# A change to a kernel

A Trainium2 kernel in Tile for eight cores. Each change is traced through the code before it is run; then its result is given, and at the end why.

## The inputs

From the reference program:

~~~python
kernel_name = 'mk_hybrid_d1_jaxref_r8_16f0fa'
~~~

The reference program's inputs, by name, type and shape, before any split over the cores:

~~~text
L0_attn_a_x: bfloat16 [8, 512, 128]
L0_attn_a_in_proj_w: bfloat16 [512, 128]
L0_attn_a_sel_proj_w: bfloat16 [2072, 128]
L0_attn_a_out_proj_w: bfloat16 [128, 512]
L0_attn_a_A_log: bfloat16 [8]
L0_attn_a_dt_bias: bfloat16 [8]
L0_attn_a_rms_weight: bfloat16 [512]
L0_attn_b_in_proj_w: bfloat16 [384, 128]
L0_attn_b_in_proj_b: bfloat16 [384]
L0_attn_b_out_proj_w: bfloat16 [128, 128]
L0_attn_b_out_proj_b: bfloat16 [128]
L0_ffn_weight: bfloat16 [128, 128]
L0_ffn_alpha: bfloat16 [1]
L0_ffn_bias: bfloat16 [128]
~~~

## The kernel

This version passes the check below.

~~~python
import math
import concourse.tile as tile
from concourse import mybir
F32 = mybir.dt.float32
BF16 = mybir.dt.bfloat16
AF = mybir.ActivationFunctionType
OP = mybir.AluOpType
AX = mybir.AxisListType
MM = OP.mult
NPE = 2
LAG = 3
def input_shard_spec() -> dict[str, tuple]:
    return {"L0_attn_a_x": (("core_a", "core_b", "hbm"), None, None)}
def kernel(tc: tile.TileContext, ins: dict, outs: list) -> None:
    nc = tc.nc
    V, S, G, T, Y = nc.vector, nc.scalar, nc.gpsimd, nc.tensor, nc.sync
    out = outs[0]
    x = ins["L0_attn_a_x"]
    win = ins["L0_attn_a_in_proj_w"]
    wsel = ins["L0_attn_a_sel_proj_w"]
    wout = ins["L0_attn_a_out_proj_w"]
    with (
        tc.sbuf_pool(name="sb", bufs=1) as sb,
        tc.sbuf_pool(name="wk", bufs=3) as wk,
        tc.psum_pool(name="pA", bufs=1) as pA,
        tc.psum_pool(name="pF", bufs=1) as pF,
        tc.psum_pool(name="pB", bufs=2) as pB,
        tc.psum_pool(name="pC", bufs=2) as pC,
        tc.psum_pool(name="pD", bufs=2) as pD,
    ):
        def ps(pool, shape, dtype=F32, name="p"):
            return pool.tile(shape, dtype, name=name, tag="p")
        S.preload_act_table_set("natural_log_exp_and_others")
        xa = sb.tile([128, 4, 128], BF16, name="xa")
        Y.dma_start(out=xa[:], in_=x[0].rearrange("(c p) d -> p c d", p=128))
        ws_n = sb.tile([24, 128], BF16, name="ws_n")
        Y.dma_start(out=ws_n[:], in_=wsel[2048:2072, :])
        wf_n = sb.tile([128, 128], BF16, name="wf_n")
        Y.dma_start(out=wf_n[:], in_=ins["L0_ffn_weight"][:, :])
        dtb = sb.tile([128, 8], BF16, name="dtb")
        G.dma_start(out=dtb[:], in_=ins["L0_attn_a_dt_bias"][:].partition_broadcast(128))
        alog = sb.tile([128, 8], BF16, name="alog")
        G.dma_start(out=alog[:], in_=ins["L0_attn_a_A_log"][:].partition_broadcast(128))
        wu_n = sb.tile([128, 4, 128], BF16, name="wu_n")
        Y.dma_start(out=wu_n[:], in_=win.rearrange("(p b) d -> p b d", b=4))
        wc = sb.tile([128, 4, 2, 128], BF16, name="wc")
        wb = sb.tile([128, 4, 2, 128], BF16, name="wb")
        for hh in range(2):
            pr = slice(hh * 64, hh * 64 + 64)
            Y.dma_start(out=wc[pr], in_=wsel[1024:2048, :].rearrange("(g k i j) d -> k i g j d", k=2, i=64, j=2)[hh])
            Y.dma_start(out=wb[pr], in_=wsel[0:1024, :].rearrange("(g k i j) d -> k i g j d", k=2, i=64, j=2)[hh])
        wo_n = sb.tile([128, 4, 128], BF16, name="wo_n")
        Y.dma_start(out=wo_n[:], in_=wout.rearrange("o (b p) -> o b p", p=128))
        xr = sb.tile([128, 4, 128], BF16, name="xr")
        Y.dma_start(out=xr[:], in_=x[0].rearrange("(p c) d -> p c d", c=4))
        rmsw = sb.tile([128, 512], BF16, name="rmsw")
        Y.dma_start(out=rmsw[:], in_=ins["L0_attn_a_rms_weight"][:].partition_broadcast(128))
        vecs = sb.tile([4, 128], BF16, name="vecs")
        Y.dma_start(out=vecs[0:3], in_=ins["L0_attn_b_in_proj_b"].rearrange("(a b) -> a b", b=128))
        Y.dma_start(out=vecs[3:4], in_=ins["L0_attn_b_out_proj_b"].rearrange("(a b) -> a b", b=128))
        alpha = sb.tile([128, 1], BF16, name="alpha")
        Y.dma_start(out=alpha[:], in_=ins["L0_ffn_alpha"][:].partition_broadcast(128))
        fbias = sb.tile([128, 128], BF16, name="fbias")
        Y.dma_start(out=fbias[:], in_=ins["L0_ffn_bias"][:].partition_broadcast(128))
        bo_b = sb.tile([128, 128], BF16, name="bo_b")
        Y.dma_start(out=bo_b[:], in_=ins["L0_attn_b_out_proj_b"][:].partition_broadcast(128))
        wqkv_n = sb.tile([128, 3, 128], BF16, name="wqkv_n")
        Y.dma_start(out=wqkv_n[:], in_=ins["L0_attn_b_in_proj_w"].rearrange("(b p) d -> p b d", b=3))
        wbo_n = sb.tile([128, 128], BF16, name="wbo_n")
        Y.dma_start(out=wbo_n[:], in_=ins["L0_attn_b_out_proj_w"][:, :])
        onesb = sb.tile([128, 128], BF16, name="onesb")
        V.memset(onesb[:], 1.0)
        eps5 = sb.tile([128, 1], F32, name="eps5")
        V.memset(eps5[:], 1e-5)
        eps6 = sb.tile([128, 1], F32, name="eps6")
        V.memset(eps6[:], 1e-6)
        toff = sb.tile([128, 2, 32], F32, name="toff")
        V.memset(toff[:, 0], 0.0)
        V.memset(toff[:, 1], 0.25)
        TTa = sb.tile([128, 4, 128], BF16, name="TTa")
        V.memset(TTa[:], 0.0)
        TTb = sb.tile([128, 4, 128], BF16, name="TTb")
        V.memset(TTb[:], 0.0)
        idb = sb.tile([128, 128], BF16, name="idb")
        G.affine_select(out=idb[:], in_=onesb[:], pattern=[[-1, 128]], compare_op=OP.is_equal,
                        fill=0.0, base=0, channel_multiplier=1)
        tri = sb.tile([128, 128], BF16, name="tri")
        G.affine_select(out=tri[:], in_=onesb[:], pattern=[[1, 128]], compare_op=OP.is_ge,
                        fill=0.0, base=0, channel_multiplier=-1)
        sh1 = sb.tile([128, 128], BF16, name="sh1")
        G.affine_select(out=sh1[:], in_=onesb[:], pattern=[[-1, 128]], compare_op=OP.is_equal,
                        fill=0.0, base=-1, channel_multiplier=1)
        sh2 = sb.tile([128, 128], BF16, name="sh2")
        G.affine_select(out=sh2[:], in_=onesb[:], pattern=[[-1, 128]], compare_op=OP.is_equal,
                        fill=0.0, base=127, channel_multiplier=128)
        um = sb.tile([128, 128], BF16, name="um")
        zerob = sb.tile([128, 128], BF16, name="zerob")
        V.memset(zerob[:], 0.0)
        G.affine_select(out=um[:], in_=zerob[:], pattern=[[1, 128]], compare_op=OP.is_ge,
                        fill=-30000.0, base=0, channel_multiplier=-1)
        blk0 = sb.tile([128, 16], BF16, name="blk0")
        G.affine_select(out=blk0[:], in_=onesb[:, 0:16], pattern=[[-8, 16]], compare_op=OP.is_ge,
                        fill=0.0, base=0, channel_multiplier=1)
        blk = sb.tile([128, 16], BF16, name="blk")
        G.affine_select(out=blk[:], in_=blk0[:], pattern=[[8, 16]], compare_op=OP.is_ge,
                        fill=0.0, base=7, channel_multiplier=-1)
        oht = sb.tile([128, 8], BF16, name="oht")
        V.tensor_tensor(out=oht[:], in0=idb[:, 0:8], in1=idb[:, 8:16], op=OP.add)
        ohd = sb.tile([128, 8], BF16, name="ohd")
        V.tensor_copy(ohd[:, 0:1], oht[:, 0:1])
        V.tensor_tensor(out=ohd[:, 1:8], in0=oht[:, 1:8], in1=oht[:, 0:7], op=OP.subtract)
        def ln_stats(src):
            st = wk.tile([128, 4, 6], F32, name="bnst")
            mv = wk.tile([128, 4, 2], F32, name="bnmv")
            for c in range(4):
                V.bn_stats(out=st[:, c], in_=src[:, c])
            for c in range(4):
                V.bn_aggr(out=mv[:, c], in_=st[:, c])
            lnv = wk.tile([128, 4], F32, name="lnv")
            S.activation(lnv[:], mv[:, :, 1], AF.Ln, bias=eps5[:])
            rs = wk.tile([128, 4], F32, name="rs")
            S.activation(rs[:], lnv[:], AF.Exp, scale=-0.5)
            return mv, rs
        def layernorm(src, dst):
            mv, rs = ln_stats(src)
            nm = wk.tile([128, 4], F32, name="nm")
            V.scalar_tensor_tensor(out=nm[:], in0=mv[:, :, 0], scalar=-1.0, in1=rs[:], op0=MM, op1=MM)
            for c in range(4):
                if c < 2:
                    V.tensor_scalar(out=dst[:, c], in0=src[:, c], scalar1=mv[:, c, 0:1],
                                    scalar2=rs[:, c:c + 1], op0=OP.subtract, op1=MM)
                else:
                    S.activation(dst[:, c], src[:, c], AF.Identity, bias=nm[:, c:c + 1], scale=rs[:, c:c + 1])
        def transpose4(src, pool):
            p = ps(pool, [128, 4, 128], BF16)
            for c in range(4):
                T.transpose(p[:, c], src[:, c], idb[:])
            return p
        def sm(name, shape=(128, 4, 8), dt=F32):
            return sb.tile(list(shape), dt, name=name)
        bc8 = lambda t: t[:].unsqueeze(1).to_broadcast([128, 4, 8])
        WT = {k: sb.tile([128, 8, 3, 64], BF16, name=f"WT{k}") for k in "cb"}
        def wevac(k, p, j, eng):
            o = WT[k][:, :, 1 + j].rearrange("d (g k) i -> d g k i", k=2)
            (S.copy if eng is S else V.tensor_copy)(o, p[:, :, j].rearrange("d g (k i) -> d g k i", k=2))
        def wtrans(k, src, eng):
            p = ps(pB, [128, 4, 2, 128], BF16)
            for g in range(4):
                for j in range(2):
                    T.transpose(p[:, g, j], src[:, g, j], idb[:])
            if eng is not None:
                for j in range(2):
                    wevac(k, p, j, eng)
            return p
        def wneg(k):
            V.tensor_scalar(out=WT[k][:, :, 0], in0=WT[k][:, :, 2], scalar1=-1.0, scalar2=None, op0=MM)
        u = sb.tile([128, 4, 512], BF16, name="u")
        wuT = sb.tile([128, 4, 128], BF16, name="wuT")
        def uproj(c, eng):
            p = ps(pC, [128, 512])
            T.matmul(p[:], zT[:, c], wuT[:].rearrange("d b (h r) -> d r b h", h=8), start=True, stop=True)
            (S.copy if eng is S else V.tensor_copy)(u[:, c], p[:])
        wos = sb.tile([128, 4, 128], BF16, name="wos")
        wbo_p = sb.tile([128, 8, 16], BF16, name="wbo_p")
        onesf = sb.tile([128, 128], F32, name="onesf")
        G.memset(onesf[:], 1.0)
        aw = sb.tile([128, 128], F32, name="aw")
        asum = sb.tile([128, 1], F32, name="asum")
        tn = sb.tile([128, 2, 128], BF16, name="tn")
        tern = sb.tile([128, 128], F32, name="tern")
        ternc = sb.tile([128, 128], BF16, name="ternc")
        thr = sb.tile([128, 2], F32, name="thr")
        tm = sb.tile([128, 1], F32, name="tm")
        alphaf = sb.tile([128, 1], F32, name="alphaf")
        wall = sb.tile([128, 8, 128], BF16, name="wall")
        wboT = sb.tile([128, 2, 128], BF16, name="wboT")
        vecT = sb.tile([128, 4], F32, name="vecT")
        bvb = sb.tile([128, 1], BF16, name="bvb")
        bof = sb.tile([128, 128], F32, name="bof")
        woT = wall[:, 0:4]
        wtT = wall[:, 4]
        wqkvF = wall[:, 5:8].rearrange("d b p -> d (b p)")
        wvT = wall[:, 7].rearrange("p (h d) -> p d h", d=8)
        fb4 = lambda: fbias[:].unsqueeze(1).to_broadcast([128, 4, 128])
        def weights_a():
            V.tensor_reduce(out=tm[:], in_=tern[:], axis=AX.X, op=OP.add)
            V.tensor_copy(alphaf[:], alpha[:])
            V.tensor_scalar(out=tm[:], in0=tm[:], scalar1=1.0 / 128.0, scalar2=None, op0=MM)
            V.tensor_scalar(out=ternc[:], in0=tern[:], scalar1=tm[:], scalar2=alphaf[:], op0=OP.subtract, op1=MM)
        def weights_b():
            p = ps(pD, [128, 8, 128], BF16)
            for b in range(4):
                T.transpose(p[:, b], wos[:, b], idb[:])
            T.transpose(p[:, 4], ternc[:], idb[:])
            for b in range(3):
                T.transpose(p[:, 5 + b], wqkv_n[:, b], idb[:])
            V.tensor_copy(wall[:], p[:])
        def weights_c():
            p = ps(pD, [128, 4, 128], BF16)
            T.transpose(p[:, 0], wbo_n[:], idb[:])
            T.transpose(p[:, 1], wbo_p[:].rearrange("p d h -> p (d h)"), idb[:])
            T.transpose(p[:, 2, 0:4], vecs[:], idb[0:4, 0:4])
            V.tensor_copy(wboT[:], p[:, 0:2])
            V.tensor_copy(vecT[:], p[:, 2, 0:4])
            V.tensor_copy(bvb[:], p[:, 2, 2:3])
        def weights_d():
            p = ps(pD, [128, 128])
            T.matmul(p[:], bvb[:].to_broadcast([128, 128]), wboT[:, 0], start=True, stop=True)
            V.tensor_tensor(out=bof[:], in0=p[:], in1=bo_b[:], op=OP.add)
        def warm(n):
            p = ps(pF, [128, 4, 128])
            for _ in range(n):
                T.matmul(p[:], zerob[:], um[:].unsqueeze(1).to_broadcast([128, 4, 128]), start=True, stop=True)
        ET = mybir.EngineType
        region = tc.manual_schedule(engines={ET.PE, ET.DVE, ET.Activation, ET.Pool})
        region.__enter__()
        wsT = sb.tile([128, 24], BF16, name="wsT")
        p = ps(pD, [128, 24], BF16)
        T.transpose(p[:], ws_n[:], idb[0:24, 0:24])
        S.copy(wsT[:], p[:])
        pE = ps(pA, [128, 4, 128], name="pE")
        pu = transpose4(wu_n, pC)
        T.matmul(pE[:], idb[:], um[:].unsqueeze(1).to_broadcast([128, 4, 128]), start=True, stop=False,
                 skip_group_check=True)
        z1 = sb.tile([128, 4, 128], BF16, name="z1")
        layernorm(xa, z1)
        zT = sb.tile([128, 4, 128], BF16, name="zT")
        p = ps(pD, [128, 4, 128], BF16)
        for c in (0, 2, 1, 3):
            T.transpose(p[:, c], z1[:, c], idb[:])
        V.tensor_copy(zT[:], p[:])
        S.copy(wuT[:], pu[:])
        aneg = sm("aneg", (128, 8))
        S.activation(aneg[:], alog[:], AF.Exp)
        S.activation(aw[:], wf_n[:], AF.Abs, accum_out=asum[:])
        psc = ps(pD, [128, 4, 24])
        for c in range(4):
            T.matmul(psc[:, c], zT[:, c], wsT[:], start=True, stop=True)
        ex = sm("ex", (128, 2, 4, 8))
        a0 = sm("a0")
        V.tensor_tensor(out=a0[:], in0=psc[:, :, 0:8], in1=bc8(dtb), op=OP.add)
        V.tensor_scalar(out=ex[:, 1], in0=psc[:, :, 8:16], scalar1=-1.0, scalar2=80.0, op0=MM, op1=OP.min)
        V.scalar_tensor_tensor(out=ex[:, 0], in0=a0[:], scalar=-1.0, in1=a0[:], op0=MM, op1=OP.min)
        ee = sm("ee", (128, 2, 4, 8))
        S.activation(ee[:], ex[:], AF.Exp)
        l1 = sm("l1")
        S.activation(l1[:], ee[:, 0], AF.Ln, bias=1.0)
        S.preload_act_table_set("trig_and_small")
        pth = ps(pF, [128, 1])
        T.matmul(pth[:], onesf[:], asum[:], start=True, stop=True)
        V.tensor_scalar(out=thr[:, 0:1], in0=pth[:], scalar1=1.0 / 16384.0, scalar2=0.7, op0=MM, op1=MM)
        V.tensor_scalar(out=thr[:, 1:2], in0=pth[:], scalar1=-1.0 / 16384.0, scalar2=0.7, op0=MM, op1=MM)
        G.tensor_scalar(out=tn[:, 0], in0=wf_n[:], scalar1=thr[:, 0:1], scalar2=None, op0=OP.is_gt)
        G.tensor_scalar(out=tn[:, 1], in0=wf_n[:], scalar1=thr[:, 1:2], scalar2=None, op0=OP.is_lt)
        G.tensor_tensor(out=tern[:], in0=tn[:, 0], in1=tn[:, 1], op=OP.subtract)
        G.tensor_tensor(out=wos[:], in0=wo_n[:], in1=rmsw[:].rearrange("p (b q) -> p b q", b=4), op=MM)
        G.tensor_copy(wbo_p[:], wbo_n[:].rearrange("p (h d) -> p d h", d=8))
        uproj(0, V)
        wtrans("c", wc, S)
        pwb = wtrans("b", wb, None)
        warm(1)
        lam = sm("lam")
        V.tensor_scalar(out=lam[:], in0=ee[:, 1], scalar1=1.0, scalar2=None, op0=OP.add)
        vv = sm("vv", (128, 3, 4, 8))
        vh = sm("vh", (128, 2, 3, 4, 8), BF16)
        V.scalar_tensor_tensor(out=vv[:, 0], in0=a0[:], scalar=0.0, in1=l1[:], op0=OP.max, op1=OP.add)
        V.tensor_tensor(out=vv[:, 1], in0=vv[:, 0], in1=psc[:, :, 16:24], op=MM)
        V.tensor_copy(vh[:, 0, 0:2], vv[:, 0:2])
        V.tensor_tensor(out=vh[:, 1, 0:2], in0=vv[:, 0:2], in1=vh[:, 0, 0:2], op=OP.subtract)
        V.reciprocal(out=lam[:], in_=lam[:])
        pcum = ps(pD, [128, 2, 4, 8])
        for k in range(2):
            T.matmul(pcum[:], tri[:], vh[:, k, 0:2], start=(k == 0), stop=False, skip_group_check=True)
            for j in range(1, 4):
                T.matmul(pcum[:, 1, j:4], onesb[:], vh[:, k, 1, 0:4 - j], start=False,
                         stop=(j == 3 and k == 1), skip_group_check=True)
        warm(3)
        MAGIC = 12582912.0
        ya = sm("ya", (128, 2, 32))
        V.scalar_tensor_tensor(out=ya[:], in0=pcum[:, 1].rearrange("p c h -> p (c h)").unsqueeze(1).to_broadcast([128, 2, 32]),
                               scalar=1.0 / (2.0 * math.pi), in1=toff[:], op0=MM, op1=OP.add)
        kk = sm("kk", (128, 2, 32))
        V.tensor_scalar(out=kk[:], in0=ya[:], scalar1=MAGIC, scalar2=MAGIC, op0=OP.add, op1=OP.subtract)
        V.tensor_tensor(out=ya[:], in0=ya[:], in1=kk[:], op=OP.subtract)
        S.activation(TTa[:, :, 0:16].rearrange("p c (k h) -> p k c h", k=2),
                     ya[:].rearrange("p k (c h) -> p k c h", c=4), AF.Sin, scale=6.283185)
        S.preload_act_table_set("natural_log_exp_and_others")
        cumA = sm("cumA")
        V.scalar_tensor_tensor(out=cumA[:], in0=pcum[:, 0], scalar=-1.0, in1=bc8(aneg), op0=MM, op1=MM)
        gam = sm("gam")
        V.tensor_tensor(out=gam[:], in0=lam[:], in1=vv[:, 0], op=MM)
        V.tensor_copy(TTb[:, :, 0:8], cumA[:])
        V.tensor_tensor(out=vv[:, 2], in0=vv[:, 0], in1=gam[:], op=OP.subtract)
        V.tensor_tensor(out=TTb[:, :, 8:16], in0=cumA[:], in1=TTb[:, :, 0:8], op=OP.subtract)
        V.tensor_copy(vh[:, 0, 2], vv[:, 2])
        wevac("b", pwb, 0, V)
        p = transpose4(TTa, pD)
        TRa = sb.tile([128, 4, 128], BF16, name="TRa")
        V.tensor_copy(TRa[:], p[:])
        V.tensor_tensor(out=vh[:, 1, 2], in0=vv[:, 2], in1=vh[:, 0, 2], op=OP.subtract)
        wneg("c")
        wevac("b", pwb, 1, V)
        wneg("b")
        tdr = nc.dram_tensor("trig_rows", [16, 512], BF16)
        Y.dma_start(out=tdr[:, :], in_=TRa[0:16].rearrange("p c t -> p (c t)"))
        trig = sb.tile([128, 8, 2, 512], BF16, name="trig")
        for h in range(NPE, 8):
            Y.dma_start(out=trig[:, h], in_=tdr[:, :].rearrange("(k h) t -> h k t", k=2)[h].partition_broadcast(128))
        p = transpose4(TTb, pD)
        TRb = sb.tile([128, 4, 128], BF16, name="TRb")
        S.copy(TRb[:], p[:])
        bcasts = {}
        def trigb(h, k):
            p = ps(pC, [128, 4, 128])
            T.matmul(p[:], idb[:, k * 8 + h:k * 8 + h + 1].to_broadcast([128, 128]), TRa[:],
                     start=True, stop=True)
            bcasts[h, k] = p
        trigb(0, 1)
        trigb(0, 0)
        ptot = ps(pD, [128, 2, 4, 8])
        for k in range(2):
            T.matmul(ptot[:, 0], onesb[:], vh[:, k, 0], start=(k == 0), stop=False, skip_group_check=True)
        for k in range(2):
            T.matmul(ptot[:, 1], sh1[:], vh[:, k, 2], start=False, stop=False, skip_group_check=True)
            T.matmul(ptot[:, 1, 0:3], sh2[:], vh[:, k, 2, 1:4], start=False, stop=(k == 1), skip_group_check=True)
        warm(2)
        zz0 = wk.tile([128, 2, 4, 128], BF16, name="zz")
        V.tensor_tensor(out=zz0[:, 1], in0=zT[:], in1=bcasts[0, 1][:], op=MM)
        ww = sm("ww")
        V.tensor_tensor(out=ww[:], in0=gam[:], in1=ptot[:, 1], op=OP.add)
        dec = sm("dec", (128, 3, 4, 8))
        V.scalar_tensor_tensor(out=dec[:, 2], in0=ptot[:, 0], scalar=-1.0, in1=bc8(aneg), op0=MM, op1=MM)
        V.tensor_scalar(out=ww[:], in0=ww[:], scalar1=1e-18, scalar2=None, op0=OP.max)
        lw = sm("lw")
        S.activation(lw[:], ww[:], AF.Ln)
        V.tensor_tensor(out=zz0[:, 0], in0=zT[:], in1=bcasts[0, 0][:], op=MM)
        nd = sm("nd")
        bs = sm("bs")
        V.tensor_tensor(out=bs[:], in0=lw[:], in1=cumA[:], op=OP.subtract)
        V.tensor_tensor(out=nd[:], in0=gam[:], in1=ww[:], op=OP.subtract)
        V.tensor_copy(dec[:, 1], cumA[:])
        V.tensor_tensor(out=dec[:, 0], in0=dec[:, 2], in1=bs[:], op=OP.add)
        edec = sm("edec", (128, 3, 4, 8))
        S.activation(edec[:], dec[:], AF.Exp)
        etot = sm("etot", dt=BF16)
        wq = sm("wq", (128, 2, 4, 8), BF16)
        V.tensor_tensor(out=wq[:], in0=TTa[:, :, 0:16].rearrange("p c (k h) -> p k c h", k=2),
                        in1=edec[:, 0].unsqueeze(1).to_broadcast([128, 2, 4, 8]), op=MM)
        V.tensor_copy(etot[:], edec[:, 2])
        uq = sb.tile([128, 2, 3, 512], BF16, name="uq")
        Q = sb.tile([128, 3, 2, 512], BF16, name="Q")
        h8 = lambda ap: ap.rearrange("p (q h) -> p q h", h=8)
        pQ = {}
        def qin(c, k, eng):
            eng.tensor_tensor(out=h8(uq[:, k, c]), in0=h8(u[:, c]),
                              in1=wq[:, k, c].unsqueeze(1).to_broadcast([128, 64, 8]), op=MM)
        def qmm(c, k):
            pQ[k] = ps(pD, [128, 512])
            T.matmul(pQ[k][:], z1[:, c], uq[:, k, c], start=True, stop=True)
        def qout(c, k):
            if c == 0:
                S.copy(Q[:, c, k], pQ[k][:])
                return
            tmp = wk.tile([128, 512], BF16, name="qtmp")
            V.tensor_tensor(out=h8(tmp[:]), in0=h8(Q[:, c - 1, k]),
                            in1=etot[:, c].unsqueeze(1).to_broadcast([128, 64, 8]), op=MM)
            V.tensor_tensor(out=Q[:, c, k], in0=pQ[k][:], in1=tmp[:], op=OP.add)
        yd = sb.tile([128, 4, 8, 64], BF16, name="yd")
        yo = sb.tile([128, 3, 8, 64], BF16, name="yo")
        yT = sb.tile([128, 4, 512], BF16, name="yT")
        yq = sb.tile([128, 4, 512], BF16, name="yq")
        Es, zzs, CBs, pgs, Ms, pys, pcb = {}, {0: zz0}, {}, {}, {}, {}, {}
        def e_mm(h):
            T.matmul(pE[:], ohd[:, h:h + 1].to_broadcast([128, 128]), TRb[:], start=False, stop=True,
                     skip_group_check=True)
            Es[h] = wk.tile([128, 4, 128], BF16, name="E")
        def e_exp(h, cs):
            for c in cs:
                S.activation(Es[h][:, c], pE[:, c], AF.Exp, bias=bs[:, c, h:h + 1])
        def dg(h):
            DG = wk.tile([128, 4, 128], BF16, name="DG", bufs=4)
            G.affine_select(out=DG[:], in_=nd[:, :, h:h + 1].to_broadcast([128, 4, 128]),
                            pattern=[[0, 4], [-1, 128]], compare_op=OP.is_equal,
                            fill=0.0, base=0, channel_multiplier=1)
            DGs[h] = DG
        DGs = {}
        def e_fix(h):
            G.tensor_tensor(out=Es[h][:], in0=Es[h][:], in1=DGs[h][:], op=OP.add)
        def rot(h):
            zz = wk.tile([128, 2, 4, 128], BF16, name="zz")
            for k in (1, 0):
                if h < NPE:
                    trigb(h, k)
                    V.tensor_tensor(out=zz[:, k], in0=zT[:], in1=bcasts[h, k][:], op=MM)
                else:
                    V.tensor_tensor(out=zz[:, k], in0=zT[:], in1=trig[:, h, k].rearrange("p (c t) -> p c t", c=4), op=MM)
            zzs[h] = zz
        def cb_mm(h, m):
            if m == 0:
                CBs[h] = sb.tile([128, 2, 4, 128], BF16, name=f"CB{h}")
            p = pcb[h, m] = ps(pB, [128, 4, 128])
            wt = WT["cb"[m]][:, h].rearrange("d a b -> d (a b)")
            T.matmul(p[:], wt[:, 64:192], zzs[h][:, 1], start=True, stop=False)
            T.matmul(p[:], wt[:, 0:128], zzs[h][:, 0], start=False, stop=True)
        def cb_out(h, m):
            S.copy(CBs[h][:, m], pcb[h, m][:])
        def gram(h):
            pg = ps(pC, [128, 4, 128])
            for c in range(4):
                T.matmul(pg[:, c], CBs[h][:, 1, c], CBs[h][:, 0, c], start=True, stop=True)
            Ms[h] = wk.tile([128, 4, 128], BF16, name="M")
            pgs[h] = pg
        def decayed(h):
            V.tensor_tensor(out=Ms[h][:], in0=pgs[h][:], in1=Es[h][:], op=MM)
        def diag(h):
            py = ps(pF, [128, 4, 64])
            for c in range(4):
                T.matmul(py[:, c], Ms[h][:, c], h8(u[:, c])[:, :, h], start=True, stop=True)
            S.copy(yd[:, :, h], py[:])
        hn = sb.tile([128, 4, 2, 3, 64], BF16, name="hn")
        def states(b):
            p = ps(pD, [128, 2, 3, 64])
            for e in range(2):
                h = 2 * b + e
                wt = WT["b"][:, h].rearrange("d a b -> d (a b)")
                for k in range(2):
                    T.matmul(p[:, e], wt[:, 64 * k:64 * k + 128],
                             Q[:, :, k].rearrange("p c (q h) -> p c q h", h=8)[:, :, :, h], start=(k == 0), stop=(k == 1))
            S.copy(hn[:, b], p[:])
        def off(b):
            py = ps(pD, [128, 3, 2, 64])
            for e in range(2):
                for c in range(3):
                    T.matmul(py[:, c, e], CBs[2 * b + e][:, 0, c + 1], hn[:, b, e, c], start=True, stop=True)
            V.tensor_tensor(out=yo[:, :, 2 * b:2 * b + 2], in0=py[:],
                            in1=edec[:, 1, 1:4, 2 * b:2 * b + 2].unsqueeze(3).to_broadcast([128, 3, 2, 64]), op=MM)
        def ytrans(b):
            p = ps(pD, [128, 4, 128])
            for c in range(4):
                T.matmul(p[:, c], yd[:, c, 2 * b:2 * b + 2].rearrange("p h q -> p (h q)"), idb[:],
                         start=True, stop=(c == 0), skip_group_check=True)
                if c:
                    T.matmul(p[:, c], yo[:, c - 1, 2 * b:2 * b + 2].rearrange("p h q -> p (h q)"), idb[:],
                             start=False, stop=True, skip_group_check=True)
            V.tensor_copy(yT[:, b].rearrange("p (c t) -> p c t", c=4), p[:])
            if b == 3:
                S.activation(yq[:, b].rearrange("p (c t) -> p c t", c=4), p[:], AF.Square)
            else:
                G.tensor_tensor(out=yq[:, b], in0=yT[:, b], in1=yT[:, b], op=MM)
        pp = {}
        def outproj(b):
            if b == 0:
                pp["s"] = ps(pB, [128, 4])
                pp["a"] = ps(pB, [128, 4, 128])
            for c in range(4):
                lw_ = yT[:, b].rearrange("p (t c) -> p c t", c=4)[:, c]
                T.matmul(pp["a"][:, c], lw_, woT[:, b], start=(b == 0 and c == 0), stop=(b == 3 and c == 3), skip_group_check=True)
            for c in range(4):
                lq_ = yq[:, b].rearrange("p (t c) -> p c t", c=4)[:, c]
                T.matmul(pp["s"][:, c:c + 1], lq_, onesb[:, 0:1], start=(b == 0 and c == 0), stop=(b == 3 and c == 3), skip_group_check=True)
        dg(0)
        e_mm(0)
        for i in range(10):
            if 2 <= i:
                diag(i - 2)
            if 1 <= i <= 8:
                gram(i - 1)
                e_fix(i - 1)
            if i + 1 < 8:
                dg(i + 1)
            if i in (1, 2):
                qin(2, i - 1, G)
            if i < 8:
                e_exp(i, (0, 1))
                cb_mm(i, 0)
                cb_out(i, 0)
                cb_mm(i, 1)
                e_exp(i, (2, 3))
                cb_out(i, 1)
            if i == 0:
                uproj(1, V)
                uproj(2, S)
                warm(2)
            if i + 1 < 8:
                rot(i + 1)
            if i == 0:
                uproj(3, V)
                qin(0, 0, V)
                qin(0, 1, V)
            if i == 1:
                qmm(0, 0)
                qmm(0, 1)
                qout(0, 0)
                qout(0, 1)
                qin(1, 0, V)
                qin(1, 1, V)
            if i == 2:
                qmm(1, 0)
                qmm(1, 1)
            if i == 6:
                off(0)
                off(1)
            if i == 7:
                ytrans(1)
            if i == 8:
                off(3)
                ytrans(2)
            if 1 <= i <= 8:
                decayed(i - 1)
            if i == 1:
                weights_a()
            if i == 2:
                qout(1, 0)
                qout(1, 1)
            if i == 3:
                weights_c()
                qmm(2, 0)
                qmm(2, 1)
                qout(2, 0)
            if i == 4:
                qout(2, 1)
                weights_b()
            if i == 5:
                weights_d()
                states(0)
                states(1)
            if i == 6:
                ytrans(0)
                states(2)
                states(3)
            if i == 7:
                off(2)
            if i == 8:
                outproj(0)
                outproj(1)
            if i + 1 < 8:
                e_mm(i + 1)
        ytrans(3)
        outproj(2)
        outproj(3)
        region.__exit__(None, None, None)
        pss, pa = pp["s"], pp["a"]
        l2 = sb.tile([128, 4], F32, name="l2")
        S.activation(l2[:], pss[:], AF.Ln, bias=eps6[:], scale=1.0 / 512.0)
        r2 = sb.tile([128, 4], F32, name="r2")
        S.activation(r2[:], l2[:], AF.Exp, scale=-0.5)
        x1 = sb.tile([128, 4, 128], BF16, name="x1")
        for c in range(4):
            V.scalar_tensor_tensor(out=x1[:, c], in0=pa[:, c], scalar=r2[:, c:c + 1], in1=xr[:, c],
                                   op0=MM, op1=OP.add)
        def ffn(src, dst):
            sbias = wk.tile([128, 4, 128], F32, name="sbias")
            G.tensor_tensor(out=sbias[:], in0=src[:], in1=fb4(), op=OP.add)
            p = transpose4(src, pD)
            zt = wk.tile([128, 4, 128], BF16, name="ztf")
            for k in range(2):
                S.copy(zt[:, 2 * k:2 * k + 2], p[:, 2 * k:2 * k + 2])
            mv, rs = ln_stats(src)
            p = ps(pB, [128, 4, 128])
            for c in range(4):
                T.matmul(p[:, c], zt[:, c], wtT, start=True, stop=True)
            for c in range(4):
                V.scalar_tensor_tensor(out=dst[:, c], in0=p[:, c], scalar=rs[:, c:c + 1], in1=sbias[:, c],
                                       op0=MM, op1=OP.add)
        x2 = sb.tile([128, 4, 128], BF16, name="x2")
        ffn(x1, x2)
        x2r = sb.tile([128, 512], BF16, name="x2r")
        grp = [list(range(8))]
        with tc.collective(replica_groups=grp, shared_outs=[x2r[:]], sems=1) as cc:
            (recv,) = cc.sems
            inc = cc.remote_dma_broadcast_einops(
                x2r[:], x2[:].rearrange("p c d -> p (c d)"), remote_sem=recv,
                rearrange="R (S i) f -> S (R i) f")
            cc.wait_inc(recv, inc, acquire=[x2r[:]])
        x2v = x2r[:].rearrange("p (c d) -> p c d", c=4)
        z3 = sb.tile([128, 4, 128], BF16, name="z3")
        layernorm(x2v, z3)
        x2b = sb.tile([128, 4, 128], F32, name="x2b")
        G.tensor_tensor(out=x2b[:], in0=x2v, in1=bof[:].unsqueeze(1).to_broadcast([128, 4, 128]), op=OP.add)
        p = transpose4(z3, pD)
        z3D = sb.tile([128, 8, 2, 64], BF16, name="z3D")
        V.tensor_copy(z3D[:, :, 0].rearrange("p s (c i) -> p c s i", c=4), p[:].rearrange("p c (s i) -> p c s i", s=8))
        S.copy(z3D[:, :, 1].rearrange("p s (c i) -> p c s i", c=4), p[:].rearrange("p c (s i) -> p c s i", s=8))
        qT = sb.tile([128, 4, 128], BF16, name="qT")
        kT = sb.tile([128, 8, 64], BF16, name="kT")
        p = ps(pA, [128, 512])
        T.matmul(p[:], wqkvF[:, 0:128], z3D[:, :, 0], start=True, stop=True)
        S.activation(qT[:].rearrange("p a b -> p (a b)"), p[:], AF.Identity, bias=vecT[:, 0:1])
        p = ps(pF, [128, 512])
        T.matmul(p[:], wqkvF[:, 128:256], z3D[:, :, 0], start=True, stop=True)
        V.tensor_scalar(out=kT[:].rearrange("p a b -> p (a b)"), in0=p[:], scalar1=vecT[:, 1:2], scalar2=None, op0=OP.add)
        v = sb.tile([128, 8, 128], BF16, name="v")
        for half in range(2):
            p = ps(pB, [128, 4, 128])
            for q in range(4):
                s = half * 4 + q
                T.matmul(p[:, q], z3D[:, s].rearrange("p a b -> p (a b)"),
                         wvT, start=True, stop=True)
            S.copy(v[:, half * 4:half * 4 + 4], p[:])
        psS = ps(pC, [128, 4, 8, 16])
        for j in range(4):
            pr = wk.tile([128, 8, 2, 64], BF16, name="pr", bufs=4)
            V.tensor_tensor(out=pr[:], in0=qT[:, j].rearrange("p (a b) -> p a b", a=2).unsqueeze(1).to_broadcast([128, 8, 2, 64]),
                            in1=kT[:].unsqueeze(2).to_broadcast([128, 8, 2, 64]), op=MM)
            for s in range(8):
                T.matmul(psS[:, j, s], pr[:, s].rearrange("p a b -> p (a b)"), blk[:], start=True, stop=True)
        mx = sb.tile([128, 4, 16], F32, name="mx")
        V.tensor_reduce(out=mx[:], in_=psS[:].rearrange("p j s h -> p j h s"), axis=AX.X, op=OP.max)
        sd = sb.tile([128, 4, 8, 16], F32, name="sd")
        V.tensor_tensor(out=sd[:], in0=psS[:], in1=mx[:].unsqueeze(2).to_broadcast([128, 4, 8, 16]), op=OP.subtract)
        es = sb.tile([128, 4, 8, 16], BF16, name="es")
        S.activation(es[:], sd[:], AF.Exp, scale=1.0 / math.sqrt(8.0))
        psum = ps(pB, [128, 4, 16])
        for s in range(8):
            T.matmul(psum[:], idb[:], es[:, :, s], start=(s == 0), stop=(s == 7))
        rsum = sb.tile([128, 4, 16], F32, name="rsum")
        V.reciprocal(out=rsum[:], in_=psum[:])
        rsb = sb.tile([128, 4, 16], BF16, name="rsb")
        V.tensor_copy(rsb[:], rsum[:])
        pb = sb.tile([128, 4, 8, 16], BF16, name="pb")
        V.tensor_tensor(out=pb[:], in0=es[:], in1=rsb[:].unsqueeze(2).to_broadcast([128, 4, 8, 16]), op=MM)
        pT = ps(pD, [128, 4, 128])
        for j in range(4):
            pv = wk.tile([128, 8, 8, 16], BF16, name="pv", bufs=4)
            V.tensor_tensor(out=pv[:], in0=v[:].rearrange("p s (d h) -> p s d h", d=8),
                            in1=pb[:, j].unsqueeze(2).to_broadcast([128, 8, 8, 16]), op=MM)
            for s in range(8):
                T.matmul(pT[:, j], pv[:, s].rearrange("p d h -> p (d h)"), idb[:], start=(s == 0), stop=(s == 7))
        aT = sb.tile([128, 4, 8, 16], BF16, name="aT")
        S.copy(aT[:].rearrange("p c s i -> p s c i"), pT[:].rearrange("p j (s c i) -> p (j s) c i", s=2, c=4))
        p = ps(pA, [128, 4, 128])
        for c in range(4):
            T.matmul(p[:, c], aT[:, c].rearrange("p s i -> p (s i)"), wboT[:, 1], start=True, stop=True)
        x3 = sb.tile([128, 4, 128], BF16, name="x3")
        V.tensor_tensor(out=x3[:], in0=p[:], in1=x2b[:], op=OP.add)
        x4 = sb.tile([128, 4, 128], BF16, name="x4")
        ffn(x3, x4)
        every = sb.tile([128, 8, 512], BF16, name="every")
        with tc.collective(replica_groups=grp, shared_outs=[every[:]], sems=1) as cc:
            (recv,) = cc.sems
            inc = cc.remote_dma_broadcast_einops(
                every[:], x4[:].rearrange("p c d -> p (c d)"), remote_sem=recv, repeat="R p f -> S p R f")
            cc.wait_inc(recv, inc, acquire=[every[:]])
        for s in range(8):
            eng = (Y, S)[s % 2]
            eng.dma_start(out=out[s].rearrange("(r i c) d -> i r (c d)", r=8, i=16),
                          in_=every[s * 16:(s + 1) * 16])
~~~

## The check

Each version is built for the chip and then run in the instruction-level simulator with its race detector on. The run must end, and the outputs must be finite and agree with the reference within bounds. A version can fail by a data race, a semaphore race, a deadlock, NaN or inf, wrong values, a read of memory that it has not written, or a refusal by the build. The simulator fills memory that was never written with NaN and refuses most reads of bytes that still belong to an earlier tile. Tile gives a tile its slot at its first write; tiles of one tag take their slots in the order in which the code first writes them, while other ready work may be reordered; a deadlock over slots is found when the kernel is built.

## Change 1, to the kernel above

~~~diff
--- before.py
+++ after.py
@@ -188,7 +188,7 @@
             V.tensor_scalar(out=tm[:], in0=tm[:], scalar1=1.0 / 128.0, scalar2=None, op0=MM)
             V.tensor_scalar(out=ternc[:], in0=tern[:], scalar1=tm[:], scalar2=alphaf[:], op0=OP.subtract, op1=MM)
         def weights_b():
-            p = ps(pD, [128, 8, 128], BF16)
+            p = ps(pC, [128, 8, 128], BF16)
             for b in range(4):
                 T.transpose(p[:, b], wos[:, b], idb[:])
             T.transpose(p[:, 4], ternc[:], idb[:])
@@ -359,7 +359,7 @@
             T.matmul(pQ[k][:], z1[:, c], uq[:, k, c], start=True, stop=True)
         def qout(c, k):
             if c == 0:
-                S.copy(Q[:, c, k], pQ[k][:])
+                (V.tensor_copy if k else S.copy)(Q[:, c, k], pQ[k][:])
                 return
             tmp = wk.tile([128, 512], BF16, name="qtmp")
             V.tensor_tensor(out=h8(tmp[:]), in0=h8(Q[:, c - 1, k]),
@@ -416,7 +416,9 @@
             py = ps(pF, [128, 4, 64])
             for c in range(4):
                 T.matmul(py[:, c], Ms[h][:, c], h8(u[:, c])[:, :, h], start=True, stop=True)
-            S.copy(yd[:, :, h], py[:])
+            pys[h] = py
+        def diag_out(h):
+            S.copy(yd[:, :, h], pys[h][:])
         hn = sb.tile([128, 4, 2, 3, 64], BF16, name="hn")
         def states(b):
             p = ps(pD, [128, 2, 3, 64])
@@ -443,7 +445,7 @@
                     T.matmul(p[:, c], yo[:, c - 1, 2 * b:2 * b + 2].rearrange("p h q -> p (h q)"), idb[:],
                              start=False, stop=True, skip_group_check=True)
             V.tensor_copy(yT[:, b].rearrange("p (c t) -> p c t", c=4), p[:])
-            if b == 3:
+            if b >= 2:
                 S.activation(yq[:, b].rearrange("p (c t) -> p c t", c=4), p[:], AF.Square)
             else:
                 G.tensor_tensor(out=yq[:, b], in0=yT[:, b], in1=yT[:, b], op=MM)
@@ -459,82 +461,86 @@
                 lq_ = yq[:, b].rearrange("p (t c) -> p c t", c=4)[:, c]
                 T.matmul(pp["s"][:, c:c + 1], lq_, onesb[:, 0:1], start=(b == 0 and c == 0), stop=(b == 3 and c == 3), skip_group_check=True)
         dg(0)
+        dg(1)
         e_mm(0)
         for i in range(10):
             if 2 <= i:
                 diag(i - 2)
             if 1 <= i <= 8:
                 gram(i - 1)
-                e_fix(i - 1)
-            if i + 1 < 8:
-                dg(i + 1)
-            if i in (1, 2):
-                qin(2, i - 1, G)
             if i < 8:
                 e_exp(i, (0, 1))
+            if 2 <= i:
+                diag_out(i - 2)
+            if i < 8:
+                e_exp(i, (2, 3))
+                e_fix(i)
+                if i + 2 < 8:
+                    dg(i + 2)
                 cb_mm(i, 0)
                 cb_out(i, 0)
                 cb_mm(i, 1)
-                e_exp(i, (2, 3))
                 cb_out(i, 1)
+            if i in (0, 1):
+                qin(2, i, G)
             if i == 0:
                 uproj(1, V)
                 uproj(2, S)
                 warm(2)
             if i + 1 < 8:
                 rot(i + 1)
+            if i + 1 < 8:
+                e_mm(i + 1)
             if i == 0:
                 uproj(3, V)
                 qin(0, 0, V)
                 qin(0, 1, V)
+                weights_c()
             if i == 1:
                 qmm(0, 0)
                 qmm(0, 1)
                 qout(0, 0)
-                qout(0, 1)
-                qin(1, 0, V)
-                qin(1, 1, V)
             if i == 2:
                 qmm(1, 0)
                 qmm(1, 1)
+            if i == 3:
+                qout(1, 1)
             if i == 6:
                 off(0)
+            if i == 7:
                 off(1)
-            if i == 7:
+                ytrans(0)
+            if i == 8:
                 ytrans(1)
-            if i == 8:
-                off(3)
+                off(2)
                 ytrans(2)
             if 1 <= i <= 8:
                 decayed(i - 1)
             if i == 1:
+                qout(0, 1)
+                weights_d()
                 weights_a()
+                qin(1, 0, V)
+                qin(1, 1, V)
             if i == 2:
                 qout(1, 0)
-                qout(1, 1)
             if i == 3:
-                weights_c()
                 qmm(2, 0)
+                weights_b()
+            if i == 4:
                 qmm(2, 1)
                 qout(2, 0)
-            if i == 4:
                 qout(2, 1)
-                weights_b()
             if i == 5:
-                weights_d()
                 states(0)
                 states(1)
             if i == 6:
-                ytrans(0)
                 states(2)
                 states(3)
-            if i == 7:
-                off(2)
             if i == 8:
+                off(3)
                 outproj(0)
                 outproj(1)
-            if i + 1 < 8:
-                e_mm(i + 1)
         ytrans(3)
         outproj(2)
         outproj(3)
~~~

### Trace

1. The hunks in order.
- `weights_b`: its PSUM tile moves from `pD` (2 slots) to `pC` (2 slots). `[128, 8, 128]` BF16 is 2048 bytes per partition, one bank.
- `qout`: for c = 0, k = 1 the PSUM-to-`Q` copy moves from ScalarE to VectorE.
- `diag`: the evacuation is split into `diag_out`, through `pys[h]`, with bank `pF` (1 slot).
- `ytrans`: b = 2 now squares from PSUM on ScalarE instead of from `yT` on GpSimd.
- Loop: `dg` runs two heads ahead; `e_fix(i)` moves into trip i; `e_mm(i + 1)` moves up behind `rot`; `qin(2, i, G)` runs at i = 0, 1; `weights_*`, `qmm`, `qout`, `off` and `ytrans` change trips.

2. `weights_b` in `pC`. In trip 3 the order is `gram(2)` (pC), then `decayed(2)`, which reads it on VectorE, then `weights_b`. `rot(4)` takes no `pC` slot, because `h < NPE` is false. In trip 4 `gram(3)` takes the next slot. With two slots and the reader `V.tensor_copy(wall[:], p[:])` written at once, no slot waits on later code. `ternc` comes from `weights_a` in trip 1, and `wos` from before the loop. This closes.

3. `qout(0, 1)` on VectorE. It reads fp32 PSUM and writes BF16 SBUF, which the Trainium skill's PSUM page allows for VectorE. In trip 1 `pD` takes pQ(0,0) and pQ(0,1); `qout(0, 0)` and `qout(0, 1)` read them; then `weights_d` takes the first slot after the ScalarE copy. Trip 2 takes pQ(1,0) and pQ(1,1). `qout(1, 0)` is in trip 2, and `qout(1, 1)` in trip 3 stands before `qmm(2, 0)`. `pQ[1]` is replaced by `qmm(2, 1)` only in trip 4. Names and slots agree.

4. `diag_out`. In trip 2 `diag(0)` fills `pF`, `e_exp(2, (0, 1))` runs, then `S.copy(yd[:, :, h], pys[h][:])`. The next `pF` writer is `diag(1)` in trip 3, behind that read. `e_exp(2)` needs `e_mm(2)`, written in trip 1. Trip 9 runs `diag(7)` and `diag_out(7)`, before `ytrans(3)`. Could ScalarE and TensorE wait on each other? Each wait points to earlier code, so no.

5. The E chain. Before trip 0: `dg(0)`, `dg(1)`, `e_mm(0)`. Trip 0: `e_exp(0)` over all four chunks, `e_fix(0)` reads `DGs[0]`, `dg(2)`. Trip 5 makes `dg(7)`, the last. DG has 4 buffers and at most 3 are live. E has 3: E(3) needs E(0), last read by `decayed(0)` in trip 1. `e_mm(i + 1)` follows all of `e_exp(i)` on the single `pE` bank, and `decayed(i - 1)` still follows `e_fix(i - 1)`. This closes.

6. `qin(2, i, G)`. The lines of trip 0 in the new order:

`if i in (0, 1): qin(2, i, G)`

`if i == 0: uproj(1, V); uproj(2, S)`

At i = 0 the call is `qin(2, 0, G)`: it writes `uq[:, 0, 2]` from `in0=h8(u[:, c])` with c = 2, and `wq[:, 0, 2]`. `wq` is written before the loop. Is `u[:, 2]` written before it? The writers of `u` are `uproj(c, eng)` alone, by `(u[:, c], p[:])`. Before the loop only `uproj(0, V)` is called, which writes `u[:, 0]`. `uproj(2, S)` stands after the `qin` in trip 0. The old code called `qin(2, 0, G)` in trip 1, behind it.

7. Can reordering rescue the read? Dependencies follow the order in which the code issues accesses. The GpSimd read of `u[:, 2]` is recorded first, and the later ScalarE copy becomes a write after a read, which must wait for it. The region is also a manual schedule over PE, DVE, Activation and Pool. So the read certainly precedes the write. `u` is an `sb` tile with its own name in a pool of one buffer; its slot was claimed by `uproj(0, V)`, so its chunk 2 is owned by `u` but not written. This is a read of unwritten bytes on every schedule, not a race, since the later write is ordered.

8. The consequence. With NaN in unwritten memory, `uq[:, 0, 2]` is NaN; it goes to `qmm(2, 0)`, `Q[:, 2, 0]`, `hn`, `yo` and the output. The trip-1 call `qin(2, 1, G)` is behind `uproj(2, S)` and is sound.

9. Does a deadlock come earlier, at build? ScalarE's `uproj(2, S)` waits for GpSimd `qin(2, 0)`, behind `e_fix(0)` and `dg(2)`. Those need `e_exp(0)` and `nd`, both earlier. `pC` in trip 0 goes `uproj(1)`, `uproj(2)`, `trigb(1, 1)`, `trigb(1, 0)`, `uproj(3)`, each with its reader directly behind. No cycle.

10. The remaining moves. `weights_c` in trip 0 uses `wbo_p`, `wbo_n` and `vecs`, all written before, and precedes `weights_d` in trip 1, which reads `bvb` and `wboT`. `qin(1, ...)` in trip 1 precedes `qmm(1, ...)` in trip 2. `states(0)` in trip 5 follows `qout(2, 1)` in trip 4.

`off(0)` in trip 6 and `off(1)` in trip 7 follow `states(0)` and `states(1)`. `ytrans(0)` is in trip 7 after `off(0)`; `ytrans(1)`, `off(2)` and `ytrans(2)` are in trip 8, with heads 4 and 5 put out by `diag_out` in trips 6 and 7. `off(3)` precedes `ytrans(3)`. `outproj(0)` and `outproj(1)` find `yT` and `yq` written.

The Square reads PSUM on ScalarE after VectorE's copy of the same bank. The PSUM page warns of collisions between engines; the scheduler that orders same-bank pairs within a tensor covers this pair.

11. Weighing. Every slot and cross-engine order checked closes except one: `qin(2, 0, G)` in trip 0 reads `u[:, 2]` before its only writer, `uproj(2, S)`. It is certain on every schedule. The forecast is a failure by reading memory never written; the NaN that follows is the same fault seen downstream.

Verdict before the run: it reads memory that it has not written, or goes out of bounds (chance of passing: 3 in 100).

### Result

The version read memory that it had not written, or went out of bounds.

~~~text
concourse.bass_interp.WorkerFailure: Worker process crashed during simulation: 1 (exit code 1), 2 (exit code 1), 3 (exit code 1), 4 (exit code 1), 5 (exit code 1), 6 (exit code 1), 7 (exit code 1), 8 (exit code 1)
Worker 1 raised RuntimeError: Attempt to read data for sbuf tensor u_191 (id: 41) accessed memory that's uninitialized
(The other workers' errors are in this exception's `raised`, and on stderr.)
~~~

## Trying a fix

Step 6 found this fault: the uninitialized read of sbuf tensor `u_191` in worker 1 is that of `qin(2, 0, G)` on `u[:, 2]`. The repair must place this call behind `uproj(2, S)`; moving the pair of lines keeps both calls in trips 0 and 1.

~~~diff
--- before.py
+++ after.py
@@ -482,10 +482,10 @@
                 cb_mm(i, 1)
                 cb_out(i, 1)
-            if i in (0, 1):
-                qin(2, i, G)
             if i == 0:
                 uproj(1, V)
                 uproj(2, S)
                 warm(2)
+            if i in (0, 1):
+                qin(2, i, G)
             if i + 1 < 8:
                 rot(i + 1)
~~~

The GpSimd read of `u[:, 2]` now follows its ScalarE writer, so it becomes an ordered read after write. GpSimd waits there for `uproj(2, S)`, which needs only earlier PE work and a `pC` slot whose reader is already written, so no cycle forms. No tile or slot is added. The other moved calls find their inputs written; a fault that the early stop hid, or a value bound, remains a small risk. Chance of passing: 93 in 100.

The patched version passed the check.

The pass confirms that `qin(2, 0, G)` behind `uproj(2, S)` reads written data; the patched version was not run on a chip. The patch cures the fault with only the order that the data need, and keeps both calls in trips 0 and 1. It gives up issuing the GpSimd call ahead of the trip-0 projections. Issuing `uproj(2, S)` above the call would also mend it.

## Why change 1 failed

Dependencies follow the order in which the code issues accesses, so a read must be issued after its writer; the rule comes from the code together with the message. Before the change, `if i in (1, 2): qin(2, i - 1, G)` put the first call a trip behind its writer. A chip would be harmed too (not run): stale SBUF bytes would enter `uq[:, 0, 2]`, then `qmm(2, 0)`, `Q[:, 2, 0]` and `states`.

The trace in hindsight. Step 6 decided it, and it holds; step 7 rightly ruled out a rescue by reordering.

Recounted: two `pC` slots, one `pF` slot, four `DG` buffers with at most two live at once, since `e_fix(i)` stands before `dg(i + 2)` (within the bound of three in step 5), and `qin(2, 1, G)` sound in trip 1 of the failing version.

The NaN path in step 8 was not run, since the simulator stopped at the read. The patched version keeps the other moves, which settles in the simulator the slot and order doubts of steps 2 to 5 and 10. The wait of `uproj(2, S)` on `qin(2, 0, G)` in step 9 is not in that version, where the wait runs the other way; but the failing version was built and reached the simulator, so no deadlock over slots stopped its build. Step 10's bank ordering between the copy and the Square rests on Tile's tracking, and a simulator pass settles nothing about the chip there.

To carry over. When a call moves earlier in the issue order, within a loop trip or across trips, find for each chunk it reads the writer whose value it needs, and check that this writer is issued above it, because a writer issued below becomes a write after the read.
